# A change to a kernel

A Trainium2 kernel in raw Bass. Each change is traced through the code before it is run; then its result is given, and at the end why.

## The inputs

From the reference program:

~~~python
kernel_name = 'mk_cond_resid_d2_seqx_r8_b74d69'
_drawn_inputs = setup_inputs
def setup_inputs(seed: int=0):
    np.random.seed(seed)
    _w = jnp.asarray
    def _rec_inputs():
        import jax
        import jax.numpy as jnp
        _rk = jax.random.key(seed)
        x = -7.109e-05 + 0.9999 * jax.random.normal(jax.random.fold_in(_rk, 1), (64, 32, 512), jnp.float32)
        _lenS = 32 - jax.random.randint(jax.random.fold_in(_rk, 7), (64,), 0, max(1, 32 // 4) + 1, jnp.int32)
        _lenS2 = 32 - jax.random.randint(jax.random.fold_in(_rk, 8), (64,), 0, max(1, 32 // 4) + 1, jnp.int32)
        itok_B_0_15 = jax.random.randint(jax.random.fold_in(_rk, 11), (64,), 0, 16, jnp.int32)
        itok_B_0_23 = jax.random.randint(jax.random.fold_in(_rk, 12), (64,), 0, 24, jnp.int32)
        return (x, itok_B_0_15, itok_B_0_23)
    x, itok_B_0_15, itok_B_0_23 = _rec_inputs()
    def _L0_cond_setup():
        import jax, jax.numpy as jnp
        import numpy as np
        MAX_LORAS = 16
        IN, OUT = (512, 512)
        B, S = (8, 256)
        key = jax.random.key(seed)
        k1, k2, k3 = jax.random.split(key, 3)
        x = jax.random.normal(k1, (B, S, IN), dtype=jnp.float32)
        adapter_ids = jax.random.randint(k2, (B,), 0, MAX_LORAS)
        weight = jax.random.normal(k3, (MAX_LORAS, OUT, IN), dtype=jnp.float32) * 0.02
        return {'x': x, 'adapter_ids': adapter_ids, 'weight': weight}
    _L0_cond_all = _L0_cond_setup()
    _L0_cond_in = {k: v for k, v in _L0_cond_all.items() if k in ('weight',)}
    del _L0_cond_all
    def _L1_cond_setup():
        import jax, jax.numpy as jnp
        import numpy as np
        R = 16
        ALPHA = 32
        SCALING = ALPHA / R
        SLOTS = 32
        IN_F = 512
        OUT_F = 512
        B, T = (8, 128)
        key = jax.random.key(seed)
        k1, k2, k3, k4, k5, k6 = jax.random.split(key, 6)
        x = jax.random.normal(k1, (B, T, IN_F), dtype=jnp.float32)
        adapter_mapping = jax.random.randint(k2, (B,), 0, SLOTS, dtype=jnp.int32)
        W = jax.random.normal(k3, (OUT_F, IN_F), dtype=jnp.float32) * 0.02
        b = jax.random.normal(k4, (OUT_F,), dtype=jnp.float32) * 0.02
        lora_As = jax.random.normal(k5, (SLOTS, IN_F, R), dtype=jnp.float32) * 0.02
        lora_Bs = jax.random.normal(k6, (SLOTS, R, OUT_F), dtype=jnp.float32) * 0.02
        return {'x': x, 'adapter_mapping': adapter_mapping, 'W': W, 'b': b, 'lora_As': lora_As, 'lora_Bs': lora_Bs}
    _L1_cond_all = _L1_cond_setup()
    _L1_cond_in = {k: v for k, v in _L1_cond_all.items() if k in ('W', 'b', 'lora_As', 'lora_Bs')}
    del _L1_cond_all
    return {'x': x, 'itok_B_0_15': itok_B_0_15, 'itok_B_0_23': itok_B_0_23, 'L0_cond_weight': _L0_cond_in['weight'], 'L1_cond_W': _L1_cond_in['W'], 'L1_cond_b': _L1_cond_in['b'], 'L1_cond_lora_As': _L1_cond_in['lora_As'], 'L1_cond_lora_Bs': _L1_cond_in['lora_Bs']}
def setup_inputs(seed=0):
    import zlib
    import numpy as np
    out = dict(_drawn_inputs(seed))
    spreads = {}
    factors = {'L1_cond_b': 3.658}
    for name, (base, spread) in spreads.items():
        noise = np.random.default_rng([zlib.crc32(name.encode()), seed]).standard_normal(out[name].shape)
        drawn = base * np.exp(spread * noise) if base else spread * noise
        out[name] = jnp.asarray(drawn.astype(out[name].dtype))
    for name, factor in factors.items():
        out[name] = (out[name] * factor).astype(out[name].dtype)
    return out
~~~

## The kernel

This version passes the check below. Parts that the changes do not touch are left out, as marked.

~~~python
import concourse.bass as bass
from concourse import mybir
from contextlib import ExitStack
B, T, D = 64, 32, 512
NA, SLOTS, R = 16, 32, 16
SCALING = 2.0
P = 128
C = D // P
G = P // T
TILES = B // G
PAIRS = TILES // 2
HALF = P // 2
IDS, ID, SLOT, LT, IOTA, K4, BROW, ONE = 0, 64, 65, 66, 130, 258, 274, 306
NPLAN = ONE + B
P32, P16, ODD, EVEN, MASK, IDENT = 0, 1, 2, 3, 4, 260
NCONST = IDENT + P
CAPS = (8, 7, 6, 6, 5, 5, 5, 4, 4, 4, 4, 4, 4, 4, 4, 4)
GAP = max(CAPS)
DUMP = B + GAP
COLS = DUMP + GAP
WIDE = GAP * T
LAG = 2
def widest(v):
    return CAPS[v]
T_ROW, T_LORA, T_ADAPTER_OF, T_ADAPTER, T_TO, T_FROM, T_COUNT, T_REDO = 0, 64, 128, 192, 208, 224, 240, 256
NTABLE = 257
PLAN_DIAG, PLAN_PLACE, PLAN_ALL = 11, 16, 19
NW, NB, NO = 7, 4, 3
STAGE = 3
W1_ITEM = 2
PIECES = ((0, 2), (2, 2), (4, 2), (6, 2), (8, 2), (10, 2), (12, 2), (14, 1), (15, 1))
TURN_BANKS = 5
RAW_BY_DVE = (9, 11, 13, 15)
RANKS_AT_ONCE = 4
RANK_BY_DVE = tuple(r for r in range(B // 2) if r // RANKS_AT_ONCE % 2 == 1)
def item(v):
    return v if v < W1_ITEM else v + 1
def window_of(i):
    return i if i < W1_ITEM else i - 1
def ranks_for(v):
    return min(B, sum(CAPS[:v + 1]))
def up_to(n, chosen):
    return sum(k < n for k in chosen)
def piece_of(i):
    return max(k for k, (first, n) in enumerate(PIECES) if first <= i)
def two_adapter_layers(nc, x, meta, weights, w1, bias, lora_a, lora_b, consts, out):
    f32, f32r, i32 = mybir.dt.float32, mybir.dt.float32r, mybir.dt.int32
    ALU, ACT, AX = mybir.AluOpType, mybir.ActivationFunctionType, mybir.AxisListType
    ctx = ExitStack()
    with ctx:
        def sb(name, shape, dt=f32):
            return ctx.enter_context(nc.sbuf_tensor(name, shape, dt))
        def sem(name):
            return ctx.enter_context(nc.semaphore(name))
        cst = sb("cst", [P, NCONST])
        warm = sb("warm", [P, 2 * P])
        ident = cst[:, IDENT:IDENT + P]
        mt = sb("mt", [B, NPLAN], i32)
# ... lines 59 to 74 left out
        w_raw = sb("w_raw", [P, NW, C, D])
        w1_hi = sb("w1_hi", [P, C, D], f32r)
        w1_lo = sb("w1_lo", [P, C, D], f32r)
        xx = sb("xx", [P, C, COLS * T])
        x_all = sb("x_all", [P, C, B * T])
# ... lines 80 to 93 left out
        PA = ctx.enter_context(nc.psum_tensor("PA", [P, C, D], f32))
        PB = ctx.enter_context(nc.psum_tensor("PB", [P, C, D], f32))
        Hb, S = PB[:, 2, :], PB[:, 3, :]
# ... lines 97 to 99 left out
        table_ps = PB[0:1, 3, 0:NTABLE]
        rows_ps = PB[:, 2, 2 * B:2 * B + TILES]
        lora_ps = PB[:, 2, 2 * B + TILES:2 * B + 3 * TILES]
        s_cst, s_meta, s_bias = sem("s_cst"), sem("s_meta"), sem("s_bias")
        w_in = [sem(f"w_in{k}") for k in range(NW)]
        w_first = sem("w_first")
        x_in = [sem(f"x_in{k}") for k in range(len(PIECES))]
# ... lines 107 to 113 left out
        table_ready, rows_ready, lora_rows_ready, redo_ready = [
            sem(n) for n in ("table_ready", "rows_ready", "lora_rows_ready", "redo_ready")]
        pads_ready, w_diag, warm_ready = sem("pads_ready"), sem("w_diag"), sem("warm_ready")
        w1_hi_ready, w1_lo_ready = sem("w1_hi_ready"), sem("w1_lo_ready")
        x_turned, raw_by_act, raw_by_dve = sem("x_turned"), sem("raw_by_act"), sem("raw_by_dve")
        ranks_by_act, ranks_by_dve = sem("ranks_by_act"), sem("ranks_by_dve")
        mm_half, x1_ready = sem("mm_half"), sem("x1_ready")
        own_hi_ready, own_lo_ready = sem("own_hi_ready"), sem("own_lo_ready")
        a_turned, a_hi_ready, a_lo_ready = sem("a_turned"), sem("a_hi_ready"), sem("a_lo_ready")
# ... lines 123 to 127 left out
            sem(n) for n in ("redo_in", "redo_turned", "redo_xa", "redo_x1_ps", "redo_x1", "redo_h_ps", "redo_h", "redo_y_ps",
                             "redo_o", "redo_out", "redo_next", "redo_seen")]
        block = ctx.enter_context(nc.Block())
        def turn_bank(i):
            k = i % TURN_BANKS
            return PA[:, k, :] if k < C else PB[:, k - C, :]
        def tile_in(i):
            return w_raw[:, STAGE + i // C, i % C, :]
        def banks(h):
            return PA[:, 2 * h:2 * h + 2, :]
        def raw_ready(eng, tiles):
            eng.wait_ge(raw_by_act, tiles - up_to(tiles, RAW_BY_DVE))
            if up_to(tiles, RAW_BY_DVE):
                eng.wait_ge(raw_by_dve, up_to(tiles, RAW_BY_DVE))
        def place_raw(eng, i):
            eng.wait_ge(x_turned, i + 1)
            to, of = x_all[:, :, P * i:P * i + P], turn_bank(i).rearrange("p (c t) -> p c t", c=C)
            return to, of
        def x_piece(k):
            i, n = PIECES[k]
            return w_raw[:, STAGE + i // C, i % C:i % C + n, :]
        def pairs(h):
            return h[:, :].rearrange("p (j t) -> p j t", j=2)
        def y_of(t):
            return PB[:, t % 2, :] if t < NA - LAG else PA[:, t - NA + LAG, :]
        def load_values(eng, names, column, n, lo, hi):
            regs = [eng.alloc_register(f"{names}{k}_{eng.engine.name}") for k in range(n)]
            eng.load(regs, table[0:1, column:column + n])
            return [eng.snap(r, min_val=lo, max_val=hi) for r in regs]
        def stored(k):
            return 16 * len(range(k, TILES - 2, NO))
        def last_rows(eng, j):
            return [load_values(eng, f"last{t}_", T_ROW + G * t + j, 2, 0, (B - 1) * T) for t in (TILES - 2, TILES - 1)]
        def store_half(eng, t, j, at):
            eng.wait_ge(o_ready, t + 1)
            for s in range(2):
                eng.dma_start(out[bass.ds(at[s], T), :], o_tok[T * (j + s):T * (j + s) + T, t % NO, :]).then_inc(o_last, 16)
        def redo_count(eng):
            eng.wait_ge(redo_ready, 1)
            return eng.value_load(table[0:1, T_REDO:T_REDO + 1], min_val=0, max_val=B)
        @block.sync
        def _(sp):
            sp.dma_start(mt[:, :], meta).then_inc(s_meta, 16)
            for k, (i, n) in enumerate(PIECES):
                sp.dma_start(x_piece(k), x[P * i:P * i + P * n, :].rearrange("(t p) d -> p t d", p=P)).then_inc(x_in[k], 16)
            def free_slot(i):
                if STAGE <= i < NW:
                    sp.wait_ge(x_turned, C * (i - STAGE) + C)
                elif i - NW == W1_ITEM:
                    sp.wait_ge(w1_lo_ready, 2)
                elif i >= NW:
                    sp.wait_ge(mm_half, 2 * window_of(i - NW) + 2)
            def adapter_in(v):
                i = item(v)
                a = sp.value_load(table[0:1, T_ADAPTER + v:T_ADAPTER + v + 1], min_val=0, max_val=NA - 1)
                if v == 0:
                    sp.dma_start(w_raw[:, 0, :, 0:2 * P], weights[bass.ds(a, 1), :, :, 0:2 * P]).then_inc(w_in[0], 16)
                    sp.dma_start(w_raw[:, 0, :, 2 * P:D], weights[bass.ds(a, 1), :, :, 2 * P:D]).then_inc(w_first, 16)
                    return
                free_slot(i)
                sp.dma_start(w_raw[:, i % NW, :, :], weights[bass.ds(a, 1), :, :, :]).then_inc(w_in[i % NW], 16)
            def lora_a_in(g):
                if g >= 2:
                    sp.wait_ge(a_turned, g - 1)
                for half in range(2):
                    at = load_values(sp, f"lora{g}_{half}_", T_LORA + 2 * G * g + G * half, G, 0, (SLOTS - 1) * R)
                    for j in range(G):
                        to = HALF * half + R * j
                        sp.dma_start(a_raw[to:to + R, g % 2, :], lora_a[bass.ds(at[j], R), :]).then_inc(a_in[g % 2], 16)
            sp.wait_ge(table_ready, 1)
            for v in range(W1_ITEM):
                adapter_in(v)
            free_slot(W1_ITEM)
            sp.dma_start(w_raw[:, W1_ITEM % NW, :, :], w1).then_inc(w_in[W1_ITEM % NW], 16)
            adapter_in(2)
            lora_a_in(0)
            adapter_in(3)
            adapter_in(4)
            sp.dma_start(bias_sb[:, :], bias).then_inc(s_bias, 16)
            redo = redo_count(sp)
            adapter_in(5)
# ... lines 209 to 222 left out
            with sp.If(redo > 0), sp.Fori(0, redo) as r:
# ... lines 224 to 226 left out
                lora = sp.value_load(table[0:1, bass.ds(r + T_LORA, 1)], min_val=0, max_val=(SLOTS - 1) * R)
                sp.dma_start(w_raw[:, 0, :, :], weights[bass.ds(a, 1), :, :, :]).then_inc(redo_in, 16)
                sp.dma_start(w_raw[:, 1, :, :], w1).then_inc(redo_in, 16)
                sp.dma_start(w_raw[0:T, 2, 0, :], x[bass.ds(row, T), :]).then_inc(redo_in, 16)
                sp.dma_start(a_raw[0:R, 0, :], lora_a[bass.ds(lora, R), :]).then_inc(redo_in, 16)
                sp.dma_start(b_raw[0:R, 0, :], lora_b[bass.ds(lora, R), :]).then_inc(redo_in, 16)
                sp.wait_ge(redo_o, r + 1)
                sp.dma_start(out[bass.ds(row, T), :], o_tok[0:T, 0, :]).then_inc(redo_out, 16)
                sp.wait_ge(redo_out, 16 * r + 16)
                sp.sem_inc(redo_next, 1)
        @block.gpsimd
        def _(pool):
            def add_identity_to_w1():
                pool.wait_ge(w_in[W1_ITEM % NW], 16)
                slot = w_raw[:, W1_ITEM % NW, :, :]
                own = bass.AP(slot.tensor, slot.offset, [list(slot.ap[0]), [D + P, C], [1, P]])
                pool.tensor_tensor(own, own, ident.unsqueeze(1).to_broadcast([P, C, P]), ALU.add).then_inc(w_diag, 1)
            def lora_b_in(t):
                if t >= NB:
                    pool.wait_ge(b_lo_ready, t - NB + 1)
                pool.indirect_dma_start(b_raw[:, t % NB, :], None, lora_b,
                                        bass.IndirectOffsetOnAxis(ap=lora_rows[:, t:t + 1], axis=0))\
                    .then_inc(b_in[t % NB], 16)
            def store(t):
                pool.wait_ge(o_ready, t + 1)
                pool.indirect_dma_start(out, bass.IndirectOffsetOnAxis(ap=rows[:, t:t + 1], axis=0),
                                        o_tok[:, t % NO, :], None).then_inc(o_out[t % NO], 16)
            pool.memset(xx[:, :, DUMP * T:COLS * T], 0.0).then_inc(pads_ready, 1)
            pool.wait_ge(s_cst, 16)
            pool.wait_ge(lora_rows_ready, 1)
            pool.wait_ge(rows_ready, 1)
            lora_b_in(0)
            lora_b_in(1)
            add_identity_to_w1()
            for v in range(NA):
                if v > LAG and v % 2 == 1:
                    store(v - LAG - 1)
                    store(v - LAG)
                if v >= LAG and v % 2 == 0:
                    lora_b_in(v - LAG + 2)
                    lora_b_in(v - LAG + 3)
        @block.scalar
        def _(act):
            act.dma_start(cst[:, :], consts).then_inc(s_cst, 16)
            def split_w1(h):
                obs = slice(2 * P * h, 2 * P * h + 2 * P)
                act.wait_ge(w_diag, 1)
                act.activation(w1_hi[:, :, obs], w_raw[:, W1_ITEM % NW, :, obs], ACT.Copy).then_inc(w1_hi_ready, 1)
            def raw_x(i):
                to, of = place_raw(act, i)
                act.activation(to, of, ACT.Copy).then_inc(raw_by_act, 1)
            def own_rank(r, row):
                at = (r + GAP) * T
                act.activation(xx[:, :, at:at + T], x_all[:, :, bass.ds(row, T)], ACT.Copy).then_inc(ranks_by_act, 1)
            def split_own(g):
                complete = min(NA, 2 * g + LAG)
                act.wait_ge(x1_ready, 2 * complete)
                if g >= 2:
                    act.wait_ge(tile_done, 2 * g - 2)
                act.activation(own[:, g % 2, :, 0, :], xx[:, :, 2 * P * g:2 * P * g + 2 * P], ACT.Copy).then_inc(own_hi_ready, 1)
            def split_a(g):
                act.wait_ge(a_turned, g + 1)
                if g >= 1:
                    act.wait_ge(h_done, g)
                act.activation(a_parts[:, :, :, 0, :], a_by, ACT.Copy).then_inc(a_hi_ready, 1)
            def split_b(t):
                act.wait_ge(b_in[t % NB], 16 * (t // NB) + 16)
                if t >= 2:
                    act.wait_ge(tile_done, t - 1)
                act.activation(b_hi[:, t % 2, :], b_raw[:, t % NB, :], ACT.Copy).then_inc(b_hi_ready, 1)
            def split_h(g):
                act.wait_ge(h_done, g + 1)
                act.activation(pairs(h_low), h_by[HALF:P, :, 0, :], ACT.Copy).then_inc(h_low_ready, 1)
                act.wait_ge(h_own_ready, g + 1)
                if g >= 1:
                    act.wait_ge(tile_done, 2 * g)
                act.activation(h_parts[0:HALF, :], h_own[:, :], ACT.Copy).then_inc(h_hi_ready, 1)
            row = {}
            def know_rows(r):
                row.update(zip(range(r, r + RANKS_AT_ONCE),
                               load_values(act, f"row{r}_", T_ROW + r, RANKS_AT_ONCE, 0, (B - 1) * T)))
            for i in range(TILES):
                if i not in RAW_BY_DVE:
                    raw_x(i)
                if i == 8:
                    act.wait_ge(table_ready, 1)
                    know_rows(0)
                    know_rows(2 * RANKS_AT_ONCE)
            raw_ready(act, TILES)
            asked = 0
            for v in range(-2, NA):
                if v >= 0:
# ... lines 319 to 342 left out
            store_half(act, TILES - 1, 2, at[1])
        @block.tensor
        def _(pe):
            def keep_warm(times, n=2 * P):
                for _ in range(times):
                    pe.matmul(PB[:, 1, 0:n], warm[:, 0:P], warm[:, 0:n], start=True, stop=True)
            def turn_x(i):
                pe.wait_ge(x_in[piece_of(i)], 16)
                if i >= TURN_BANKS:
                    raw_ready(pe, i - TURN_BANKS + 1)
                for c in range(C):
                    mm = pe.transpose(turn_bank(i)[:, P * c:P * c + P], tile_in(i)[:, P * c:P * c + P], ident)
                mm.then_inc(x_turned, 1)
            pe.wait_ge(warm_ready, 1)
            keep_warm(5)
            pe.wait_ge(s_cst, 16)
            pe.wait_ge(s_plan, PLAN_DIAG)
            pe.matmul(bc_ps, mf[:, ONE:ONE + B], diag[:, :], start=True, stop=True).then_inc(bc_ready, 1)
            turn_x(0)
            turn_x(1)
            pe.wait_ge(s_plan, PLAN_PLACE)
            for j in range(G):
                mm = pe.matmul(rows_ps[T * j:T * j + T, :], mf[:, BROW:BROW + T], place[:, j:B:G], start=True, stop=True)
            mm.then_inc(rows_ps_ready, 1)
            pe.matmul(table_ps[:, T_ROW:T_ROW + B], mf[:, BROW:BROW + 1], place[:, :], start=True, stop=True)
            pe.matmul(table_ps[:, T_LORA:T_LORA + B], mf[:, SLOT:SLOT + 1], place[:, :], start=True, stop=True)
# ... lines 369 to 377 left out
            for j in range(G):
                for e in range(2):
                    mm = pe.matmul(lora_ps[T * j:T * j + T, TILES * e:TILES * (e + 1)], m16[:, :],
                                   place[:, 2 * (j % 2) + e:B:G], start=True, stop=True)
            mm.then_inc(lora_ps_ready, 1)
            for i in range(3, TILES):
                turn_x(i)
                if i % 2 == 1:
                    keep_warm(1, P)
            def turn_a(g):
                pe.wait_ge(a_in[g % 2], 128 * (g // 2) + 128)
                if g >= 1:
                    pe.wait_ge(a_lo_ready, g)
                for c in range(C):
                    mm = pe.transpose(S[:, P * c:P * c + P], a_raw[:, g % 2, P * c:P * c + P], ident)
                mm.then_inc(a_turned, 1)
            def window(v, at):
                slot, n, need = item(v) % NW, widest(v) * T, ranks_for(v)
                pe.wait_ge(ranks_by_act, need - up_to(need, RANK_BY_DVE))
                pe.wait_ge(ranks_by_dve, up_to(need, RANK_BY_DVE))
                for ob in range(C):
                    h = ob // 2
                    if ob == 3 and v >= LAG - 1 and v % 2 == 1:
                        turn_a((v - LAG + 1) // 2)
                    if ob % 2 == 0:
                        if (v, h) == (0, 1):
                            pe.wait_ge(w_first, 16)
                        elif h == 0:
                            pe.wait_ge(w_in[slot], 16 * (item(v) // NW) + 16)
                        if v >= 1:
                            pe.wait_ge(x1_ready, 2 * v + h - 1)
                    for c in range(C):
                        mm = pe.matmul(banks(h)[:, ob % 2, 0:n], w_raw[:, slot, c, P * ob:P * ob + P],
                                       xx[:, c, bass.ds(at, n)], start=(c == 0), stop=(c == C - 1))
                    if ob % 2 == 1:
                        mm.then_inc(mm_half, 1)
            def base(t):
                if 2 <= t < NA - LAG:
                    pe.wait_ge(o_ready, t - 1)
                k, ts = t // 2 % 2, slice(P * (t % 2), P * (t % 2) + P)
                for c in range(C):
                    pe.matmul(y_of(t), own[:, k, c, 0, ts], w1_hi[:, c, :], start=(c == 0), stop=False)
                    pe.matmul(y_of(t), own[:, k, c, 0, ts], w1_lo[:, c, :], start=False, stop=False)
                    pe.matmul(y_of(t), own[:, k, c, 1, ts], w1_hi[:, c, :], start=False, stop=False)
            def lora_h(g):
                pe.wait_ge(own_lo_ready, g + 1)
                pe.wait_ge(a_lo_ready, g + 1)
                if g >= 1:
                    pe.wait_ge(h_own_ready, g)
                for j in range(2):
                    for c in range(C):
                        mm = pe.matmul(h_by[:, j, :, :], a_parts[:, c, j, :, :], own[:, g % 2, c, :, P * j:P * j + P],
                                       start=(c == 0), stop=(c == C - 1))
                mm.then_inc(h_done, 1)
            def adapted(t):
                pe.wait_ge(h_lo_ready, t // 2 + 1)
                pe.wait_ge(b_lo_ready, t + 1)
                h = h_parts[:, P * (t % 2):P * (t % 2) + P]
                pe.matmul(y_of(t), h, b_hi[:, t % 2, :], start=False, stop=False)
                pe.matmul(y_of(t), h, b_lo[:, t % 2, :], start=False, stop=True).then_inc(tile_done, 1)
            keep_warm(2)
            pe.wait_ge(table_ready, 1)
            pe.wait_ge(lora_rows_ready, 1)
            pe.wait_ge(pads_ready, 1)
            for v in range(NA):
                if v % 4 == 0:
                    at = load_values(pe, f"from{v}_", T_FROM + v, 4, GAP * T, (GAP + B - 1) * T)
                window(v, at[v % 4])
# ... lines 446 to 461 left out
            with pe.If(redo > 0), pe.Fori(0, redo) as r:
# ... lines 463 to 466 left out
                for c in range(C):
                    mm = pe.transpose(PA[:, 0, P + R * c:P + R * c + R], a_raw[0:R, 0, P * c:P * c + P], ident[0:R, 0:R])
                mm.then_inc(redo_turned, 1)
                pe.wait_ge(redo_xa, r + 1)
                pe.sem_inc(redo_seen, 1)
# ... lines 472 to 490 left out
        def _(dve):
            steps = [0]
            def step(ins):
                steps[0] += 1
                ins.then_inc(s_plan, 1)
            def settle():
                dve.wait_ge(s_plan, steps[0])
            def one(k):
                return small[:, k:k + 1]
            dve.memset(warm[:, :], 1.0).then_inc(warm_ready, 1)
            for v in range(NA):
                if v == 0 or CAPS[v] != CAPS[v - 1]:
                    last = max(u for u in range(v, NA) if len(set(CAPS[v:u + 1])) == 1)
                    dve.memset(caps[:, v:last + 1], float(CAPS[v])).then_inc(caps_ready, 1)
            ids, own_id, row0 = mf[:, IDS:IDS + B], mf[:, ID:ID + 1], mf[:, BROW:BROW + 1]
            dve.wait_ge(s_meta, 16)
            step(dve.tensor_copy(mf[:, IDS:K4], mt[:, IDS:K4]))
            step(dve.tensor_copy(mf[:, BROW:NPLAN], mt[:, BROW:NPLAN]))
# ... lines 509 to 515 left out
            settle()
            step(dve.scalar_tensor_tensor(one(KEY), one(CNT), float(NA * B * T), one(KEY1), ALU.mult, ALU.add))
            step(dve.tensor_scalar(one(LEAD), one(WITHIN), 0.0, None, ALU.is_equal))
            dve.wait_ge(s_cst, 16)
            settle()
            step(dve.tensor_scalar(diag[:, 0:B], ident[0:B, 0:B], one(KEY), None, ALU.mult))
            step(dve.tensor_scalar(diag[:, B:2 * B], ident[0:B, 0:B], one(LEAD), None, ALU.mult))
# ... lines 523 to 534 left out
            dve.wait_ge(rows_ps_ready, 1)
            dve.tensor_scalar(rows[:, :], rows_ps, cst[:, P32:P32 + 1], None, ALU.add).then_inc(rows_ready, 1)
            settle()
            step(dve.tensor_scalar(of_visit[:, :], mf[:, IOTA:IOTA + NA], one(BEFORE), one(LEAD), ALU.is_equal, ALU.mult))
# ... lines 539 to 549 left out
            def split_w1(h):
                obs = slice(2 * P * h, 2 * P * h + 2 * P)
                dve.wait_ge(w1_hi_ready, h + 1)
                dve.tensor_tensor(w1_lo[:, :, obs], w_raw[:, W1_ITEM % NW, :, obs], w1_hi[:, :, obs],
                                  ALU.subtract).then_inc(w1_lo_ready, 1)
            def raw_x(i):
                to, of = place_raw(dve, i)
                dve.tensor_copy(to, of).then_inc(raw_by_dve, 1)
            def own_rank(r, row):
                at = (r + GAP) * T
                dve.tensor_copy(xx[:, :, at:at + T], x_all[:, :, bass.ds(row, T)]).then_inc(ranks_by_dve, 1)
            def take_x1(v, h, to, at):
                n, obs = widest(v) * T, slice(2 * h, 2 * h + 2)
                dve.wait_ge(mm_half, 2 * v + h + 1)
                dve.tensor_tensor(xx[:, obs, bass.ds(to, n)], banks(h)[:, :, 0:n], xx[:, obs, bass.ds(at, n)], ALU.add)\
                    .then_inc(x1_ready, 1)
            def split_own(g):
                dve.wait_ge(own_hi_ready, g + 1)
                dve.tensor_tensor(own[:, g % 2, :, 1, :], xx[:, :, 2 * P * g:2 * P * g + 2 * P], own[:, g % 2, :, 0, :],
                                  ALU.subtract).then_inc(own_lo_ready, 1)
            def split_a(g):
                dve.wait_ge(a_hi_ready, g + 1)
                dve.tensor_tensor(a_parts[:, :, :, 1, :], a_by, a_parts[:, :, :, 0, :], ALU.subtract).then_inc(a_lo_ready, 1)
            def split_b(t):
                dve.wait_ge(b_hi_ready, t + 1)
                dve.tensor_tensor(b_lo[:, t % 2, :], b_raw[:, t % NB, :], b_hi[:, t % 2, :], ALU.subtract)\
                    .then_inc(b_lo_ready, 1)
# ... lines 577 to 589 left out
            def split_h(g):
                dve.wait_ge(h_hi_ready, g + 1)
                dve.tensor_tensor(h_parts[HALF:P, :], h_own[:, :], h_parts[0:HALF, :], ALU.subtract).then_inc(h_lo_ready, 1)
            def take_out(t):
                dve.wait_ge(tile_done, t + 1)
                if t >= NO:
                    dve.wait_ge(o_out[t % NO], 16 * (t // NO))
                dve.tensor_tensor(o_tok[:, t % NO, :], y_of(t), bias_sb[:, :], ALU.add).then_inc(o_ready, 1)
# ... lines 598 to 600 left out
            step(dve.tensor_scalar(even_part[:, :], lora_ps[:, 0:TILES], cst[:, EVEN:EVEN + 1], None, ALU.mult))
            dve.wait_ge(caps_ready, sum(v == 0 or CAPS[v] != CAPS[v - 1] for v in range(NA)))
            step(dve.tensor_tensor(over[:, 0:NA], table_ps[:, T_COUNT:T_COUNT + NA], caps[:, :], ALU.is_gt))
            settle()
            step(dve.tensor_reduce(over[:, NA:NA + 1], over[:, 0:NA], AX.X, ALU.max))
            settle()
            dve.tensor_scalar(table[:, T_REDO:T_REDO + 1], over[:, NA:NA + 1], float(B), None, ALU.mult).then_inc(redo_ready, 1)
            dve.tensor_tensor(lora_rows[:, :], even_part[:, :], odd_part[:, :], ALU.add).then_inc(lora_rows_ready, 1)
            row = {}
            def know_rows(r):
                row.update(zip(range(r, r + RANKS_AT_ONCE),
                               load_values(dve, f"row{r}_", T_ROW + r, RANKS_AT_ONCE, 0, (B - 1) * T)))
            for r in RANK_BY_DVE[::RANKS_AT_ONCE]:
                know_rows(r)
            for i in RAW_BY_DVE:
                raw_x(i)
            raw_ready(dve, TILES)
            asked = 0
            for v in range(-2, NA):
                while asked < ranks_for(min(v + 2, NA - 1)):
                    if asked in RANK_BY_DVE:
                        own_rank(asked, row[asked])
                    asked += 1
                if v < 0:
                    continue
# ... lines 626 to 635 left out
                    split_a((v - LAG + 1) // 2)
                take_x1(v, 1, to[v % 4], at[v % 4])
                if v == LAG:
                    dve.wait_ge(s_bias, 16)
                    redo = redo_count(dve)
                if v >= LAG and v % 2 == 0:
                    own_h((v - LAG) // 2)
# ... lines 643 to 656 left out
            with dve.If(redo > 0), dve.Fori(0, redo) as r:
                dve.wait_ge(redo_turned, r + 1)
                dve.tensor_copy(redo_x[:, 0, 0:P + C * R], PA[:, 0, 0:P + C * R]).then_inc(redo_xa, 1)
                dve.wait_ge(redo_x1_ps, r + 1)
                dve.tensor_tensor(redo_x[:, 1, 0:P], PA[:, 1, 0:P], redo_x[:, 0, 0:P], ALU.add).then_inc(redo_x1, 1)
                dve.wait_ge(redo_h_ps, r + 1)
                dve.tensor_scalar(h_own[0:R, 0:T], Hb[0:R, 0:T], SCALING, None, ALU.mult).then_inc(redo_h, 1)
                dve.wait_ge(redo_y_ps, r + 1)
                dve.tensor_tensor(o_tok[0:T, 0, :], PB[0:T, 0, :], bias_sb[0:T, :], ALU.add).then_inc(redo_o, 1)
def integers(ids, slots):
    import numpy as np
    b = np.arange(B)
    c = np.zeros((B, NPLAN), ids.dtype)
    c[:, IDS:IDS + B], c[:, ID], c[:, SLOT] = ids[None, :], ids, slots
    c[:, LT:LT + B] = b[None, :] < b[:, None]
    c[:, IOTA:IOTA + P] = np.arange(P)[None, :]
    c[:, K4:K4 + NA] = G * np.arange(NA)
    c[:, BROW:BROW + T] = T * b[:, None]
    c[:, ONE:ONE + B] = 1
    return c
def constants():
    import numpy as np
    p = np.arange(P)
    c = np.zeros((P, NCONST), np.float32)
    c[:, P32], c[:, P16] = p % T, p % R
    c[:, ODD], c[:, EVEN] = p // R % 2, 1 - p // R % 2
    c[:, MASK:MASK + 2 * P] = SCALING * (p[:, None] // R == np.arange(2 * P)[None, :] // T)
    c[:, IDENT:IDENT + P] = np.eye(P)
    return c
def kernel(x, itok_B_0_15, itok_B_0_23, L0_cond_weight, L1_cond_W, L1_cond_b, L1_cond_lora_As, L1_cond_lora_Bs):
# ... lines 687 to 703 left out
    args = [nc.dram_tensor(k, v.shape, mybir.dt.from_np(v.dtype), kind="ExternalInput").ap() for k, v in arrays.items()]
    out = nc.dram_tensor("out", (B * T, D), mybir.dt.float32, kind="ExternalOutput").ap()
# ... lines 706 to 709 left out
~~~

## The check

Each version is built for the chip and then run in the instruction-level simulator with its race detector on. The run must end, and the outputs must be finite and agree with the reference within bounds. A version can fail by a data race, a semaphore race, a deadlock, NaN or inf, wrong values, a read of memory that it has not written, or a refusal by the build. The simulator fills memory that was never written with NaN and refuses most reads of bytes that still belong to an earlier tile.

## Change 1, to the kernel above

~~~diff
--- before.py
+++ after.py
@@ -28,9 +28,14 @@
 NW, NB, NO = 7, 4, 3
 STAGE = 3
 W1_ITEM = 2
+FHALF = D // 2
+UNITS = TILES
 PIECES = ((0, 2), (2, 2), (4, 2), (6, 2), (8, 2), (10, 2), (12, 2), (14, 1), (15, 1))
+PIECES_AHEAD_OF_W = 6
 TURN_BANKS = 5
+RAW_BY_ACT = tuple(range(UNITS // 2)) + (8, 10, 12, 14, 15)
 RAW_BY_DVE = (9, 11, 13, 15)
+FIRST = CAPS[0]
 RANKS_AT_ONCE = 4
 RANK_BY_DVE = tuple(r for r in range(B // 2) if r // RANKS_AT_ONCE % 2 == 1)
 def item(v):
@@ -41,8 +46,10 @@
     return min(B, sum(CAPS[:v + 1]))
 def up_to(n, chosen):
     return sum(k < n for k in chosen)
-def piece_of(i):
-    return max(k for k, (first, n) in enumerate(PIECES) if first <= i)
+def piece_of(u):
+    return max(k for k, (first, n) in enumerate(PIECES) if first <= u)
+def half_and_tile(u):
+    return u // (UNITS // 2), 2 * (u % (UNITS // 2))
 def two_adapter_layers(nc, x, meta, weights, w1, bias, lora_a, lora_b, consts, out):
     f32, f32r, i32 = mybir.dt.float32, mybir.dt.float32r, mybir.dt.int32
     ALU, ACT, AX = mybir.AluOpType, mybir.ActivationFunctionType, mybir.AxisListType
@@ -100,7 +107,7 @@
         table_ps = PB[0:1, 3, 0:NTABLE]
         rows_ps = PB[:, 2, 2 * B:2 * B + TILES]
         lora_ps = PB[:, 2, 2 * B + TILES:2 * B + 3 * TILES]
-        s_cst, s_meta, s_bias = sem("s_cst"), sem("s_meta"), sem("s_bias")
+        s_cst, s_meta, s_mask, s_bias = sem("s_cst"), sem("s_meta"), sem("s_mask"), sem("s_bias")
         w_in = [sem(f"w_in{k}") for k in range(NW)]
         w_first = sem("w_first")
         x_in = [sem(f"x_in{k}") for k in range(len(PIECES))]
@@ -116,6 +123,7 @@
         pads_ready, w_diag, warm_ready = sem("pads_ready"), sem("w_diag"), sem("warm_ready")
         w1_hi_ready, w1_lo_ready = sem("w1_hi_ready"), sem("w1_lo_ready")
         x_turned, raw_by_act, raw_by_dve = sem("x_turned"), sem("raw_by_act"), sem("raw_by_dve")
+        first_by_act, first_by_dve = sem("first_by_act"), sem("first_by_dve")
         ranks_by_act, ranks_by_dve = sem("ranks_by_act"), sem("ranks_by_dve")
         mm_half, x1_ready = sem("mm_half"), sem("x1_ready")
         own_hi_ready, own_lo_ready = sem("own_hi_ready"), sem("own_lo_ready")
@@ -128,24 +136,36 @@
             sem(n) for n in ("redo_in", "redo_turned", "redo_xa", "redo_x1_ps", "redo_x1", "redo_h_ps", "redo_h", "redo_y_ps",
                              "redo_o", "redo_out", "redo_next", "redo_seen")]
         block = ctx.enter_context(nc.Block())
-        def turn_bank(i):
-            k = i % TURN_BANKS
+        def turn_bank(u, c=0):
+            if u in RAW_BY_ACT and u in RAW_BY_DVE:
+                return PB[:, 0 if c == 0 else 3, :]
+            f = u // (UNITS // 2)
+            k = u % TURN_BANKS if f == 0 else u % C + C
             return PA[:, k, :] if k < C else PB[:, k - C, :]
         def tile_in(i):
             return w_raw[:, STAGE + i // C, i % C, :]
         def banks(h):
             return PA[:, 2 * h:2 * h + 2, :]
-        def raw_ready(eng, tiles):
-            eng.wait_ge(raw_by_act, tiles - up_to(tiles, RAW_BY_DVE))
-            if up_to(tiles, RAW_BY_DVE):
-                eng.wait_ge(raw_by_dve, up_to(tiles, RAW_BY_DVE))
-        def place_raw(eng, i):
-            eng.wait_ge(x_turned, i + 1)
-            to, of = x_all[:, :, P * i:P * i + P], turn_bank(i).rearrange("p (c t) -> p c t", c=C)
-            return to, of
+        def raw_ready(eng, units):
+            eng.wait_ge(raw_by_act, up_to(units, RAW_BY_ACT))
+            if up_to(units, RAW_BY_DVE):
+                eng.wait_ge(raw_by_dve, up_to(units, RAW_BY_DVE))
+        def place_raw(eng, u, c0, n):
+            f, i = half_and_tile(u)
+            eng.wait_ge(x_turned, u + 1)
+            to = x_all[:, 2 * f + c0:2 * f + c0 + n, P * i:P * i + 2 * P]
+            return to, turn_bank(u, c0)[:, 2 * P * c0:2 * P * c0 + 2 * P * n].rearrange("p (c t) -> p c t", c=n)
+        def x_from(k):
+            (u, n), (f, i) = PIECES[k], half_and_tile(PIECES[k][0])
+            return x[P * i:P * i + 2 * P * n, FHALF * f:FHALF * f + FHALF].rearrange("(t p) d -> p t d", p=P)
         def x_piece(k):
-            i, n = PIECES[k]
-            return w_raw[:, STAGE + i // C, i % C:i % C + n, :]
+            (u, n), (f, i) = PIECES[k], half_and_tile(PIECES[k][0])
+            return w_raw[:, STAGE + i // C, i % C:i % C + 2 * n, FHALF * f:FHALF * f + FHALF]
+        def first_half_of(r, row):
+            return xx[:, 0:2, (r + GAP) * T:(r + GAP) * T + T], x_all[:, 0:2, bass.ds(row, T)]
+        def rest_of(r, row):
+            c0 = 2 if r < FIRST else 0
+            return xx[:, c0:C, (r + GAP) * T:(r + GAP) * T + T], x_all[:, c0:C, bass.ds(row, T)]
         def pairs(h):
             return h[:, :].rearrange("p (j t) -> p j t", j=2)
         def y_of(t):
@@ -167,12 +187,11 @@
             return eng.value_load(table[0:1, T_REDO:T_REDO + 1], min_val=0, max_val=B)
         @block.sync
         def _(sp):
-            sp.dma_start(mt[:, :], meta).then_inc(s_meta, 16)
-            for k, (i, n) in enumerate(PIECES):
-                sp.dma_start(x_piece(k), x[P * i:P * i + P * n, :].rearrange("(t p) d -> p t d", p=P)).then_inc(x_in[k], 16)
+            for k in range(PIECES_AHEAD_OF_W):
+                sp.dma_start(x_piece(k), x_from(k)).then_inc(x_in[k], 16)
             def free_slot(i):
                 if STAGE <= i < NW:
-                    sp.wait_ge(x_turned, C * (i - STAGE) + C)
+                    sp.wait_ge(x_turned, UNITS // 2 + 2 * (i - STAGE) + 2)
                 elif i - NW == W1_ITEM:
                     sp.wait_ge(w1_lo_ready, 2)
                 elif i >= NW:
@@ -181,8 +200,10 @@
                 i = item(v)
                 a = sp.value_load(table[0:1, T_ADAPTER + v:T_ADAPTER + v + 1], min_val=0, max_val=NA - 1)
                 if v == 0:
-                    sp.dma_start(w_raw[:, 0, :, 0:2 * P], weights[bass.ds(a, 1), :, :, 0:2 * P]).then_inc(w_in[0], 16)
-                    sp.dma_start(w_raw[:, 0, :, 2 * P:D], weights[bass.ds(a, 1), :, :, 2 * P:D]).then_inc(w_first, 16)
+                    sp.dma_start(w_raw[:, 0, 0:2, :], weights[bass.ds(a, 1), :, 0:2, :]).then_inc(w_first, 16)
+                    for k in range(PIECES_AHEAD_OF_W, len(PIECES)):
+                        sp.dma_start(x_piece(k), x_from(k)).then_inc(x_in[k], 16)
+                    sp.dma_start(w_raw[:, 0, 2:C, :], weights[bass.ds(a, 1), :, 2:C, :]).then_inc(w_in[0], 16)
                     return
                 free_slot(i)
                 sp.dma_start(w_raw[:, i % NW, :, :], weights[bass.ds(a, 1), :, :, :]).then_inc(w_in[i % NW], 16)
@@ -252,7 +273,7 @@
                 pool.indirect_dma_start(out, bass.IndirectOffsetOnAxis(ap=rows[:, t:t + 1], axis=0),
                                         o_tok[:, t % NO, :], None).then_inc(o_out[t % NO], 16)
             pool.memset(xx[:, :, DUMP * T:COLS * T], 0.0).then_inc(pads_ready, 1)
-            pool.wait_ge(s_cst, 16)
+            pool.wait_ge(s_cst, 32)
             pool.wait_ge(lora_rows_ready, 1)
             pool.wait_ge(rows_ready, 1)
             lora_b_in(0)
@@ -267,17 +288,22 @@
                     lora_b_in(v - LAG + 3)
         @block.scalar
         def _(act):
-            act.dma_start(cst[:, :], consts).then_inc(s_cst, 16)
+            act.dma_start(mt[:, :], meta).then_inc(s_meta, 16)
+            act.dma_start(ident, consts[:, IDENT:IDENT + P]).then_inc(s_cst, 16)
+            act.dma_start(cst[:, 0:MASK], consts[:, 0:MASK]).then_inc(s_cst, 16)
             def split_w1(h):
                 obs = slice(2 * P * h, 2 * P * h + 2 * P)
                 act.wait_ge(w_diag, 1)
                 act.activation(w1_hi[:, :, obs], w_raw[:, W1_ITEM % NW, :, obs], ACT.Copy).then_inc(w1_hi_ready, 1)
-            def raw_x(i):
-                to, of = place_raw(act, i)
+            def raw_x(u):
+                to, of = place_raw(act, u, 0, 2 if u not in RAW_BY_DVE else 1)
                 act.activation(to, of, ACT.Copy).then_inc(raw_by_act, 1)
+            def first_rank(r, row):
+                to, of = first_half_of(r, row)
+                act.activation(to, of, ACT.Copy).then_inc(first_by_act, 1)
             def own_rank(r, row):
-                at = (r + GAP) * T
-                act.activation(xx[:, :, at:at + T], x_all[:, :, bass.ds(row, T)], ACT.Copy).then_inc(ranks_by_act, 1)
+                to, of = rest_of(r, row)
+                act.activation(to, of, ACT.Copy).then_inc(ranks_by_act, 1)
             def split_own(g):
                 complete = min(NA, 2 * g + LAG)
                 act.wait_ge(x1_ready, 2 * complete)
@@ -305,14 +331,20 @@
             def know_rows(r):
                 row.update(zip(range(r, r + RANKS_AT_ONCE),
                                load_values(act, f"row{r}_", T_ROW + r, RANKS_AT_ONCE, 0, (B - 1) * T)))
-            for i in range(TILES):
-                if i not in RAW_BY_DVE:
-                    raw_x(i)
-                if i == 8:
-                    act.wait_ge(table_ready, 1)
-                    know_rows(0)
+            for u in RAW_BY_ACT[:UNITS // 2]:
+                raw_x(u)
+            act.dma_start(cst[:, MASK:IDENT], consts[:, MASK:IDENT]).then_inc(s_mask, 16)
+            act.wait_ge(table_ready, 1)
+            know_rows(0)
+            raw_ready(act, UNITS // 2)
+            for r in range(FIRST):
+                if r not in RANK_BY_DVE:
+                    first_rank(r, row[r])
+            for u in RAW_BY_ACT[UNITS // 2:]:
+                raw_x(u)
+                if u == 10:
                     know_rows(2 * RANKS_AT_ONCE)
-            raw_ready(act, TILES)
+            raw_ready(act, UNITS)
             asked = 0
             for v in range(-2, NA):
                 if v >= 0:
@@ -343,19 +375,24 @@
             store_half(act, TILES - 1, 2, at[1])
         @block.tensor
         def _(pe):
-            def keep_warm(times, n=2 * P):
+            def keep_warm(times, n=2 * P, to=PB[:, 1, :]):
                 for _ in range(times):
-                    pe.matmul(PB[:, 1, 0:n], warm[:, 0:P], warm[:, 0:n], start=True, stop=True)
-            def turn_x(i):
-                pe.wait_ge(x_in[piece_of(i)], 16)
-                if i >= TURN_BANKS:
-                    raw_ready(pe, i - TURN_BANKS + 1)
-                for c in range(C):
-                    mm = pe.transpose(turn_bank(i)[:, P * c:P * c + P], tile_in(i)[:, P * c:P * c + P], ident)
+                    pe.matmul(to[:, 0:n], warm[:, 0:P], warm[:, 0:n], start=True, stop=True)
+            def turn_x(u):
+                f, i = half_and_tile(u)
+                pe.wait_ge(x_in[piece_of(u)], 16)
+                if f == 0 and u >= TURN_BANKS:
+                    raw_ready(pe, u - TURN_BANKS + 1)
+                if f == 1:
+                    raw_ready(pe, max(UNITS // 2, u - C + (2 if u in RAW_BY_ACT and u in RAW_BY_DVE else 1)))
+                for c in range(2):
+                    for t in range(2):
+                        mm = pe.transpose(turn_bank(u, c)[:, P * (2 * c + t):P * (2 * c + t) + P],
+                                          tile_in(i + t)[:, FHALF * f + P * c:FHALF * f + P * c + P], ident)
                 mm.then_inc(x_turned, 1)
             pe.wait_ge(warm_ready, 1)
             keep_warm(5)
-            pe.wait_ge(s_cst, 16)
+            pe.wait_ge(s_cst, 32)
             pe.wait_ge(s_plan, PLAN_DIAG)
             pe.matmul(bc_ps, mf[:, ONE:ONE + B], diag[:, :], start=True, stop=True).then_inc(bc_ready, 1)
             turn_x(0)
@@ -380,10 +417,20 @@
                     mm = pe.matmul(lora_ps[T * j:T * j + T, TILES * e:TILES * (e + 1)], m16[:, :],
                                    place[:, 2 * (j % 2) + e:B:G], start=True, stop=True)
             mm.then_inc(lora_ps_ready, 1)
-            for i in range(3, TILES):
-                turn_x(i)
-                if i % 2 == 1:
-                    keep_warm(1, P)
+            for u in range(3, UNITS // 2):
+                turn_x(u)
+            keep_warm(1)
+            pe.wait_ge(table_ready, 1)
+            pe.wait_ge(lora_rows_ready, 1)
+            pe.wait_ge(redo_ready, 1)
+            pe.wait_ge(pads_ready, 1)
+            at = load_values(pe, "from0_", T_FROM, 4, GAP * T, (GAP + B - 1) * T)
+            turn_x(8)
+            turn_x(9)
+            keep_warm(2, to=PA[:, 3, :])
+            turn_x(10)
+            turn_x(11)
+            keep_warm(1, to=PA[:, 3, :])
             def turn_a(g):
                 pe.wait_ge(a_in[g % 2], 128 * (g // 2) + 128)
                 if g >= 1:
@@ -391,26 +438,39 @@
                 for c in range(C):
                     mm = pe.transpose(S[:, P * c:P * c + P], a_raw[:, g % 2, P * c:P * c + P], ident)
                 mm.then_inc(a_turned, 1)
+            def block(v, at, ob, cs):
+                h, slot, n = ob // 2, item(v) % NW, widest(v) * T
+                for c in cs:
+                    mm = pe.matmul(banks(h)[:, ob % 2, 0:n], w_raw[:, slot, c, P * ob:P * ob + P],
+                                   xx[:, c, bass.ds(at, n)], start=(c == 0), stop=(c == C - 1))
+                if ob % 2 == 1 and C - 1 in cs:
+                    mm.then_inc(mm_half, 1)
+            def first_window(at):
+                pe.wait_ge(first_by_act, FIRST - up_to(FIRST, RANK_BY_DVE))
+                pe.wait_ge(first_by_dve, up_to(FIRST, RANK_BY_DVE))
+                pe.wait_ge(w_first, 16)
+                block(0, at, 0, (0, 1))
+                block(0, at, 1, (0, 1))
+                for u in range(12, UNITS):
+                    turn_x(u)
+                block(0, at, 2, (0, 1))
+                block(0, at, 3, (0, 1))
+                pe.wait_ge(ranks_by_act, FIRST - up_to(FIRST, RANK_BY_DVE))
+                pe.wait_ge(ranks_by_dve, up_to(FIRST, RANK_BY_DVE))
+                pe.wait_ge(w_in[0], 16)
+                for ob in range(C):
+                    block(0, at, ob, (2, 3))
             def window(v, at):
-                slot, n, need = item(v) % NW, widest(v) * T, ranks_for(v)
+                need = ranks_for(v)
                 pe.wait_ge(ranks_by_act, need - up_to(need, RANK_BY_DVE))
                 pe.wait_ge(ranks_by_dve, up_to(need, RANK_BY_DVE))
+                pe.wait_ge(w_in[item(v) % NW], 16 * (item(v) // NW) + 16)
                 for ob in range(C):
-                    h = ob // 2
                     if ob == 3 and v >= LAG - 1 and v % 2 == 1:
                         turn_a((v - LAG + 1) // 2)
                     if ob % 2 == 0:
-                        if (v, h) == (0, 1):
-                            pe.wait_ge(w_first, 16)
-                        elif h == 0:
-                            pe.wait_ge(w_in[slot], 16 * (item(v) // NW) + 16)
-                        if v >= 1:
-                            pe.wait_ge(x1_ready, 2 * v + h - 1)
-                    for c in range(C):
-                        mm = pe.matmul(banks(h)[:, ob % 2, 0:n], w_raw[:, slot, c, P * ob:P * ob + P],
-                                       xx[:, c, bass.ds(at, n)], start=(c == 0), stop=(c == C - 1))
-                    if ob % 2 == 1:
-                        mm.then_inc(mm_half, 1)
+                        pe.wait_ge(x1_ready, 2 * v + ob // 2 - 1)
+                    block(v, at, ob, range(C))
             def base(t):
                 if 2 <= t < NA - LAG:
                     pe.wait_ge(o_ready, t - 1)
@@ -435,11 +495,8 @@
                 h = h_parts[:, P * (t % 2):P * (t % 2) + P]
                 pe.matmul(y_of(t), h, b_hi[:, t % 2, :], start=False, stop=False)
                 pe.matmul(y_of(t), h, b_lo[:, t % 2, :], start=False, stop=True).then_inc(tile_done, 1)
-            keep_warm(2)
-            pe.wait_ge(table_ready, 1)
-            pe.wait_ge(lora_rows_ready, 1)
-            pe.wait_ge(pads_ready, 1)
-            for v in range(NA):
+            first_window(at[0])
+            for v in range(1, NA):
                 if v % 4 == 0:
                     at = load_values(pe, f"from{v}_", T_FROM + v, 4, GAP * T, (GAP + B - 1) * T)
                 window(v, at[v % 4])
@@ -516,7 +573,7 @@
             settle()
             step(dve.scalar_tensor_tensor(one(KEY), one(CNT), float(NA * B * T), one(KEY1), ALU.mult, ALU.add))
             step(dve.tensor_scalar(one(LEAD), one(WITHIN), 0.0, None, ALU.is_equal))
-            dve.wait_ge(s_cst, 16)
+            dve.wait_ge(s_cst, 32)
             settle()
             step(dve.tensor_scalar(diag[:, 0:B], ident[0:B, 0:B], one(KEY), None, ALU.mult))
             step(dve.tensor_scalar(diag[:, B:2 * B], ident[0:B, 0:B], one(LEAD), None, ALU.mult))
@@ -552,12 +609,15 @@
                 dve.wait_ge(w1_hi_ready, h + 1)
                 dve.tensor_tensor(w1_lo[:, :, obs], w_raw[:, W1_ITEM % NW, :, obs], w1_hi[:, :, obs],
                                   ALU.subtract).then_inc(w1_lo_ready, 1)
-            def raw_x(i):
-                to, of = place_raw(dve, i)
+            def raw_x(u):
+                to, of = place_raw(dve, u, *((0, 2) if u not in RAW_BY_ACT else (1, 1)))
                 dve.tensor_copy(to, of).then_inc(raw_by_dve, 1)
+            def first_rank(r, row):
+                to, of = first_half_of(r, row)
+                dve.tensor_copy(to, of).then_inc(first_by_dve, 1)
             def own_rank(r, row):
-                at = (r + GAP) * T
-                dve.tensor_copy(xx[:, :, at:at + T], x_all[:, :, bass.ds(row, T)]).then_inc(ranks_by_dve, 1)
+                to, of = rest_of(r, row)
+                dve.tensor_copy(to, of).then_inc(ranks_by_dve, 1)
             def take_x1(v, h, to, at):
                 n, obs = widest(v) * T, slice(2 * h, 2 * h + 2)
                 dve.wait_ge(mm_half, 2 * v + h + 1)
@@ -610,15 +670,22 @@
             def know_rows(r):
                 row.update(zip(range(r, r + RANKS_AT_ONCE),
                                load_values(dve, f"row{r}_", T_ROW + r, RANKS_AT_ONCE, 0, (B - 1) * T)))
-            for r in RANK_BY_DVE[::RANKS_AT_ONCE]:
-                know_rows(r)
-            for i in RAW_BY_DVE:
-                raw_x(i)
-            raw_ready(dve, TILES)
+            know_rows(RANKS_AT_ONCE)
+            raw_ready(dve, UNITS // 2)
+            for r in RANK_BY_DVE:
+                if r < FIRST:
+                    first_rank(r, row[r])
+            for u in RAW_BY_DVE:
+                raw_x(u)
+                if u == 11:
+                    know_rows(3 * RANKS_AT_ONCE)
+            raw_ready(dve, UNITS)
             asked = 0
             for v in range(-2, NA):
                 while asked < ranks_for(min(v + 2, NA - 1)):
                     if asked in RANK_BY_DVE:
+                        if asked not in row:
+                            know_rows(asked)
                         own_rank(asked, row[asked])
                     asked += 1
                 if v < 0:
@@ -636,6 +703,7 @@
                     split_a((v - LAG + 1) // 2)
                 take_x1(v, 1, to[v % 4], at[v % 4])
                 if v == LAG:
+                    dve.wait_ge(s_mask, 16)
                     dve.wait_ge(s_bias, 16)
                     redo = redo_count(dve)
                 if v >= LAG and v % 2 == 0:
~~~

### Trace

1. The hunks, in order.
   - Constants: UNITS=16, FHALF=256, PIECES_AHEAD_OF_W=6, RAW_BY_ACT = 0..7 plus 8, 10, 12, 14, 15, FIRST=8.
   - `piece_of`, `half_and_tile`: a unit is now two tiles by half the columns.
   - Semaphores `s_mask`, `first_by_act`, `first_by_dve`.
   - `turn_bank`, `raw_ready`, `place_raw`, `x_from`, `x_piece`, `first_half_of`, `rest_of`: PA, PB, x_all, xx, w_raw.
   - sync: six pieces first, new `free_slot` counts, w item 0 split by c with three pieces between.
   - gpsimd: s_cst wait 32.
   - scalar: loads meta, ident, cst[0:4], later the mask; new raw and rank order.
   - tensor: `keep_warm` target, `turn_x`, redo_ready wait, `block`, `first_window`, `window`.
   - vector: s_cst 32, raw and rank order, lazy `know_rows`, s_mask wait.

2. Staging of x. Unit u has f=u//8, i=2*(u%8). Piece 0 (0,2): tiles 0..3, columns 0:256, into slot 3, positions 0:4. Piece 4 (8,2): the same tiles, columns 256:512. Piece 7 (14,1): i=12, slot 6, positions 0:2. Piece 8 (15,1): i=14, slot 6, positions 2:4. Source rows P*i to P*i+2*P*n give 2n tiles, so the shapes are equal. All 16 tiles by both halves are covered once, each with its own x_in[k].

3. Is a staging slot overwritten too early? `sp.wait_ge(x_turned, UNITS // 2 + 2 * (i - STAGE) + 2)`: item 3 waits 10. Slot 3 feeds units 0, 1, 8, 9, and the tenth increment is unit 9. Item 6 waits 16, unit 15 being the last reader of slot 6. The Trainium skill's TensorE page states that matmuls complete in program order, so these counts are sufficient.

4. Constants. ident and cst[:, 0:4] both raise s_cst, and the printed waiters all ask for 32, the whole total; no partial fill can satisfy one. The mask, columns 4:260, arrives under s_mask. Who reads it? own_h, which is partly left out, is first called at v == LAG, after `dve.wait_ge(s_mask, 16)`. P32 and EVEN lie in the first four columns, under s_cst. meta moves to ACT with the same s_meta.

5. Banks of the first half. Units 0..3 use PA0..3, unit 4 PB0, units 5, 6, 7 PA0, PA1, PA2. Unit 5 waits raw_ready(1), unit 7 raw_ready(3); all are ACT's, so raw_by_act at 1 and 3. That is one drained user per reused bank.

6. Banks of the second half. Units 8..11 use PB0..3, 12..14 PB0..2; unit 15 puts c=0 in PB0 columns 0:256 and c=1 in PB3 columns 256:512.
   - Units 8..11 wait for all eight first-half units: raw_by_act 8. PB0's unit 4 is drained.
   - PB1 was written only by keep_warm on the same engine.
   - PB2 held rows_ps and lora_ps, PB3 table_ps. Could DVE still read them? The `over` read of table_ps is settled before redo_ready is raised. The even_part read of lora_ps is a step before those settles. PE waits table_ready, lora_rows_ready and redo_ready before unit 8. Odd_part's line is left out; its consumer raises lora_rows_ready.
   - Unit 12 waits 9, unit 13 waits 10, unit 14 waits 11. Unit 15 waits 15-4+2=13: raw_by_act 11 (0..7, 8, 10, 12) and raw_by_dve 2 (9, 11). It needs unit 12 out of PB0 and unit 11 out of PB3; both are inside.

7. Does unit 15 collide when two engines read it? ACT takes (c0=0, n=1) from PB0, DVE (1, 1) from PB3, so the engines use different banks. The PSUM page of the Trainium skill makes ACT and DVE on one bank and quadrant an error; the split c banks avoid that. Destinations are x_all c=2 and c=3. Totals are 13 ACT and 4 DVE increments, just what `raw_ready(eng, 16)` asks.

8. Layout. Transposes write columns P*(2c+t); place_raw views 2P*c0 onward as n by 256 and writes x_all[2f+c0.., P*i : P*i+2P]. Unit 11: f=1, i=6, so chunks 2 and 3, tiles 6 and 7. That agrees with `FHALF * f + P * c` on input.

9. keep_warm to PA[:, 3]: unit 3 last used PA3 and raw_ready(8) has been waited on in turn_x(8). Block 3 later starts PA3 afresh. The name `block` is local to the tensor function, so `@block` for DVE is unaffected.

10. Window 0. The first halves of ranks 0..3 come from ACT, 4..7 from DVE, each after raw_ready(8), so x_all chunks 0 and 1 are whole. Concurrent raw_x(8..) writes chunks 2 and 3 only. PE waits first_by_act 4, first_by_dve 4 and w_first, which now covers c=0,1 over all columns. It then waits ranks_by_act 4, ranks_by_dve 4 and w_in[0] 16 for c=2,3. `rest_of` gives c0=2 for r<8, and 0 for r≥8, which no first_rank fills.

11. Does the split accumulation survive? Blocks 0..3 each have their own bank, PA0..3. start occurs at c=0 only. Between the halves of one block run PB transposes and the other blocks' matmuls in their own banks, so another group's first_mm cannot clear these written-bits. mm_half rises at ob 1 and ob 3 when 3 is in cs: exactly two increments, after the last contribution.

12. Later readers. take_x1(0, 0) waits mm_half 1, which follows PE's waits on all four rank semaphores, so DVE sees ACT's parts of xx. window(1) needs rank counts for 15 ranks; each rank copy comes after raw_ready(16). So turn_a(0) into PB3 during window 1 and base into PB0 follow the draining of unit 15. `x1_ready >= 2 * v + ob // 2 - 1` gives 1 and 2 for v=1, guarding both bank pairs. Turn_a never fired at v=0. Lines 446 to 461 are left out; whether they act at v=0 is not visible, though the visible lagged calls start at LAG-1.

13. Rows on DVE: 4..7 are loaded first, 12..15 after unit 11; asked=20 and asked=28 trigger `know_rows`, each at a group start. The at values for v=1..3 come from the list loaded before turn_x(8). Slot 0's item 7 still expects w_in[0] at 32: item 0 gives 16, item 7 the next 16.

14. A cycle? SP needs table_ready before pieces 6..8, while the planning matmuls and turns 0..2 need only pieces 0 and 1. PE's turn 8 needs redo_ready, raised by DVE before it waits for any raw unit. ACT's raw_x(0..7) needs only turns 0..7. Unit 12 needs ACT's raw_x(8), which follows first_rank and table_ready. Unit 13 needs DVE's raw_x(9). adapter_in(2) needs x_turned 10, before any window matmul; adapter_in(4) needs 14, and that turn depends on w_first and x pieces queued earlier. PE's w_in[0] is issued before any free_slot wait. Nothing closes a loop.

15. Weighing: no fault appears in the printed lines. The riskiest new access is the reuse of PB0..PB3 for turned x while planning data sat in PB2 and PB3; `pe.wait_ge(redo_ready, 1)` and the raw_ready(13) wait of unit 15 close it. The remaining doubt is in left-out lines that use the mask or act at v=0. The forecast is that the version passes.

Verdict before the run: it passes the check (chance of passing: 87 in 100).

### Result

The version passed the check. It also gave the right result on a Trainium2 chip.

## Why change 1 passed

A near version failed with a data race:

~~~text
PsumBankConflict: PSUM bank conflict (core 0): Activation READ(PB) and the earlier DVE READ(PB) both use PSUM bank 7, partitions 0-31, and nothing orders them: the earlier instruction is DVE instruction #45 and engine Activation is only synchronized with DVE instructions through #43.
Prior Instruction I-3044 : DVE TensorCopy wait:S[x_turned]>=16 out=[dt.float32@x_all_set+7936:[[8192, 128], [1, 256]]] in=[dt.float32@PB_set+1792:[[2048, 128], [1, 256]]]  update:S[raw_by_dve]++1
[cut]
~~~

From that version to this one:

~~~diff
--- before.py
+++ after.py
@@ -137,5 +137,7 @@
                              "redo_o", "redo_out", "redo_next", "redo_seen")]
         block = ctx.enter_context(nc.Block())
-        def turn_bank(u):
+        def turn_bank(u, c=0):
+            if u in RAW_BY_ACT and u in RAW_BY_DVE:
+                return PB[:, 0 if c == 0 else 3, :]
             f = u // (UNITS // 2)
             k = u % TURN_BANKS if f == 0 else u % C + C
@@ -153,5 +155,5 @@
             eng.wait_ge(x_turned, u + 1)
             to = x_all[:, 2 * f + c0:2 * f + c0 + n, P * i:P * i + 2 * P]
-            return to, turn_bank(u)[:, 2 * P * c0:2 * P * c0 + 2 * P * n].rearrange("p (c t) -> p c t", c=n)
+            return to, turn_bank(u, c0)[:, 2 * P * c0:2 * P * c0 + 2 * P * n].rearrange("p (c t) -> p c t", c=n)
         def x_from(k):
             (u, n), (f, i) = PIECES[k], half_and_tile(PIECES[k][0])
@@ -383,8 +385,8 @@
                     raw_ready(pe, u - TURN_BANKS + 1)
                 if f == 1:
-                    raw_ready(pe, max(UNITS // 2, u - C + 1))
+                    raw_ready(pe, max(UNITS // 2, u - C + (2 if u in RAW_BY_ACT and u in RAW_BY_DVE else 1)))
                 for c in range(2):
                     for t in range(2):
-                        mm = pe.transpose(turn_bank(u)[:, P * (2 * c + t):P * (2 * c + t) + P],
+                        mm = pe.transpose(turn_bank(u, c)[:, P * (2 * c + t):P * (2 * c + t) + P],
                                           tile_in(i + t)[:, FHALF * f + P * c:FHALF * f + P * c + P], ident)
                 mm.then_inc(x_turned, 1)
~~~

Unit 15 is the only unit in both `RAW_BY_ACT` and `RAW_BY_DVE`: ACT copies its c=0 part and DVE its c=1 part, both released by `x_turned` 16, with no wait between them. `return PB[:, 0 if c == 0 else 3, :]` puts the parts in PB0 and PB3.

The near version used `u % C + C` = 7 for both parts. Its message names bank 7, the DVE TensorCopy reading `PB_set+1792` (3*512+256, the c=1 columns) and an Activation read of PB that nothing orders with it. The pair's second instruction is cut, but that ACT read is unit 15's c=0 copy: the repair changes the banks and the wait of unit 15 alone, and the version then passed. The bank rule comes from the message and from the Trainium skill's PSUM page, where two reads by ACT and DVE on one bank and quadrant collide on the chip too.

Moving c=0 to PB0 reuses unit 12's bank, so the wait rises from raw_ready(12) to raw_ready(13): raw_by_act 11 and raw_by_dve 2. That covers unit 12 in PB0 and unit 11 in PB3. The new bank without the new wait was not run.

Window 0's groups stay in PA0 to PA3 while units 12 to 15 turn in PB, so no `start` clears their bits.

The trace in hindsight. The forecast was right. Step 7 decided it: it named the ACT and DVE reads of unit 15 and the separate banks, and step 6 gave the wait of 13 that makes the reuse of PB0 safe. The weighing in step 15 puts the planning data in PB2 and PB3 first, yet it also cites the raw_ready(13) wait; the ACT and DVE pair was the sharper risk. Steps 4, 6 and 12 leaned on left-out lines (`own_h`, the odd_part read, lines 446 to 461); the pass settles those doubts for the simulator, and the chip run gave the right result.

To carry over. When one PSUM tile's evacuation is split between ACT and DVE, check that the parts lie in different banks or quadrants, or that a wait orders them, even if the columns are disjoint, and recount the wait that frees each bank newly reused.
